# A change to a kernel

A Trainium2 kernel in raw Bass. Each change is traced through the code before it is run; then its result is given, and at the end why.

## The inputs

The reference program's inputs, by name, type and shape:

~~~text
x: float32 [3125, 64]
src: int32 [100000]
dst: int32 [100000]
edge_attr_32: float32 [100000, 32]
L1_gnn_We: float32 [32, 64]
L1_gnn_be: float32 [64]
L1_gnn_W1: float32 [64, 64]
L1_gnn_b1: float32 [64]
L1_gnn_gamma: float32 [64]
L1_gnn_beta: float32 [64]
L1_gnn_W2: float32 [64, 64]
L1_gnn_b2: float32 [64]
L2_gnn_W: float32 [64, 64]
L2_gnn_b: float32 [64]
L2_gnn_Wr: float32 [64, 64]
L2_gnn_br: float32 [64]
L3_gnn_W: float32 [64, 256]
L3_gnn_att_src: float32 [1, 4, 64]
L3_gnn_att_dst: float32 [1, 4, 64]
L3_gnn_bias: float32 [64]
~~~

## The kernel

This version passes the check below. Parts that the changes do not touch are left out, as marked.

~~~python
from contextlib import ExitStack
import concourse.bass as bass
from concourse import mybir
ALU = mybir.AluOpType
ACT = mybir.ActivationFunctionType
AX = mybir.AxisListType.X
F32 = mybir.dt.float32
F16 = mybir.dt.float16
BF16 = mybir.dt.bfloat16
I32 = mybir.dt.int32
P = 128
LO = 2048.0
class Count:
    def __init__(self, eng, sem):
        self.eng, self.sem, self.n, self.base = eng, sem, 0, 0
    def add(self, ins):
        ins.then_inc(self.sem, 1)
        self.n += 1
        return ins
    def here(self):
        self.eng.wait_ge(self.sem, self.base + self.n)
    def loop(self, i, per):
        self.base, self.n0, self.per = i * per, self.n, per
    def end(self, times):
        assert self.n - self.n0 == self.per, (self.n - self.n0, self.per)
        self.base, self.n = 0, self.n0 + self.per * times
def gnn_kernel(nc, x, dst, edges, We, be, W1, b1, gamma, beta, W2, b2, Wl, bl, Wr, br, Wg, att_s, att_d, bias_g, out):
    N, D = x.shape
    E = dst.shape[0]
    DE = edges.shape[1] - 2
    T = -(-N // P)
    W = 13
    K = 4
    WG = 11
    G = 22
    SLOT = P * K
    NW = W * WG * G
    ROW = 160
    R = E // ROW
    NC = WG * K
    KEY = T * W
    EC = DE + 2
    H = att_s.shape[1]
    TP = T * P
    BL = [(t, min(4, T - t)) for t in range(0, T, 4)]
    NB = len(BL)
    HOPS = 10
    EPS = 1e-5
    LAST = N - (T - 1) * P
    XS = 256.0
    S1 = D + 1
    RB = 6
    NG = 5
    NT = T // NG
    BANKS = ((0, 3, 2, 4, 5), (1, 0, 3, 2, 4), (5, 1, 0, 3, 2), (4, 5, 1, 0, 2), (3, 4, 5, 1, 2))
    EARLY = 15
    SEED = float(0x5F3759DF)
    RING = 3
    SLOTS = 2
    PART = ((0, 0, 6), (1, 2, 6), (1, 6, 13), (2, 5, 13), (3, 9, 13))
    NODES = ((0, 6), (2, 13), (5, 13), (9, 13))
    WIDE = [(T * (b_ - a_) + 1) // 2 * 2 for a_, b_ in NODES]
    OK = [sum(WIDE[:k]) for k in range(K + 1)]
    UNITS = ((0, 3), (3, 6), (6, 9), (9, WG))
    U = 3
    NU = len(UNITS)
    GE = 125
    GC = E // GE
    BIG = 3e38
    GS = H * D + H
    WIDEST = 16.0
    STEEP = 2.0 ** 40
    MOST = 2048.0
    with ExitStack() as ctx:
        def sb(name, shape, dt):
            return ctx.enter_context(nc.sbuf_tensor(name, shape, dt))
        def ps(name, shape, dt=F32):
            return ctx.enter_context(nc.psum_tensor(name, shape, dt))
        def sem(name):
            return ctx.enter_context(nc.semaphore(name))
        starts_d = nc.dram_tensor("starts_d", (256,), I32)
        C = sb("C", [P, T, TP], F16)
# ... lines 83 to 109 left out
        with ExitStack() as built:
            def bb(name, shape, dt):
                return built.enter_context(nc.sbuf_tensor(name, shape, dt))
            iota_p = bb("iota_p", [P, P], F16)
            iota_key = bb("iota_key", [P, OK[K]], F16)
            iota_j = bb("iota_j", [P, W, 2], F16)
            iota_t = bb("iota_t", [P, T, 2], F16)
            woff = bb("woff", [P, WG, K], F32)
            with ExitStack() as search:
                def tb(name, shape, dt):
                    return search.enter_context(nc.sbuf_tensor(name, shape, dt))
# ... lines 121 to 126 left out
                st_i = tb("st_i", [P, 2], I32)
            raw = bb("raw", [P, 2, WG, K, EC], I32)
            ohp = bb("ohp", [P, SLOTS * U, K, P], F16)
            ohk = bb("ohk", [P, SLOTS * U, OK[K]], F16)
            ohj = bb("ohj", [P, 2, W, NC], F16)
            oht = bb("oht", [P, 2, T, NC], F16)
            eahl = bb("eahl", [P, NC, 2 * DE + 1], F16)
            ki = bb("ki", [P, 2, WG, K], I32)
            key2 = bb("key2", [P, 2, WG, K, 2], F16)
            pl2 = bb("pl2", [P, 2, WG, K, 2], F16)
            dl16 = bb("dl16", [P, WG, K], F16)
            kt1 = bb("kt1", [P, WG, K], F16)
            tv16 = bb("tv16", [P, WG, K], F16)
        xs = sb("xs", [P, T, D], F32)
        with ExitStack() as layers:
            def lb(name, shape, dt):
                return layers.enter_context(nc.sbuf_tensor(name, shape, dt))
            GH = lb("GH", [P, 2, T, 2 * D], F16)
            plo = lb("plo", [P, 2, 4, D], F32)
            S = lb("S", [P, 2, 4, D], F32)
            V = lb("V", [P, 2, 4, D], F32)
# ... lines 148 to 152 left out
        F = sb("F", [P, T, 4 * S1], F16)
        FN = sb("FN", [P, T, 2 * S1], F16)
# ... lines 155 to 183 left out
        def gb(n, dt):
            a = place[0]
            place[0] += n * (1 if dt == F16 else 2)
            place[0] += place[0] % 2
            v_ = Cs[:, a:a + n * (1 if dt == F16 else 2)]
            return v_ if dt == F16 else v_.bitcast(dt)
# ... lines 190 to 217 left out
        gh_d = nc.dram_tensor("gh_d", (TP, 2 * D), F16).ap()
        ts_d = nc.dram_tensor("ts_d", (TP, GS), F32).ap()
        td_d = nc.dram_tensor("td_d", (TP, 2 * H), F32).ap()
# ... lines 221 to 234 left out
        s_rows = sem("s_rows")
        s_start = sem("s_start")
        s_startd = sem("s_startd")
        s_startrow = sem("s_startrow")
        s_raw = [sem(f"s_raw{i}") for i in range(2)]
        s_ki = sem("s_ki")
        s_kt = sem("s_kt")
        s_pl = sem("s_pl")
        s_ohj = sem("s_ohj")
        s_oht = sem("s_oht")
        s_oh = sem("s_oh")
        s_deg = sem("s_deg")
        s_ohused = sem("s_ohused")
        s_evict = sem("s_evict")
        s_chk = sem("s_chk")
        s_chks = sem("s_chks")
        s_wsq = sem("s_wsq")
        s_flag = sem("s_flag")
        s_wsqs = sem("s_wsqs")
# ... lines 254 to 260 left out
        AGO = WG
        HALVES = ((0, 6), (6, WG))
        def back(w):
            return RING if w >= RING else max(k for k in range(WG) if k % RING == w) * -1 + WG + w
        def attrs(par, w0, w1_):
            return raw[:, par].bitcast(F32).rearrange("p w k c -> p (w k) c")[:, w0 * K:w1_ * K, 2:]
        def by_act(h, b, t):
            return t % 10 != 8 if h == H - 1 or b in (0, NG - 1) else t % 5 != 3
        def steps(h, b, t):
            return sum(by_act(h_, b_, t_) for h_ in range(H) for b_ in range(NG) for t_ in range(T) if (h_, b_, t_) <= (h, b, t))
        def pairs_of(t0):
            return F[:, t0:t0 + NT, :].rearrange("p t (e l c) -> p (t e) l c", e=2, l=2)
        def unit(h, b, t):
            return (h * NG + b) * T + t
        TURN = {}
# ... lines 276 to 279 left out
        def before(h, b, j):
            mine = TURN[h, b, j]
            same = [n_ for (h_, b_, j_), n_ in TURN.items() if BANKS[b_][j_] == BANKS[b][j] and n_ < mine]
            return max(same) + 1 if same else 0
        def gathered(kk, i=None):
            return (g_gath[2 + (kk - 8) // 4], (kk - 8) % 4) if i is None else (g_gath[kk], i)
# ... lines 286 to 372 left out
        s_degacc = sem("s_degacc")
        s_hi = sem("s_hi")
        s_dif = sem("s_dif")
        s_lo = sem("s_lo")
        s_v = sem("s_v")
        s_g = sem("s_g")
# ... lines 379 to 381 left out
        def _(sp):
# ... lines 383 to 387 left out
            sp.wait_ge(s_startrow, 16)
            def load_half(g, par, half):
                w0, w1_ = HALVES[half]
                _, begins = nc.values_load_multi_w_load_instructions(
                    starts_row[0:1, bass.ds(g * WG + w0, w1_ - w0)], engines=[mybir.EngineType.SP], min_val=0, max_val=E,
                    skip_runtime_bounds_check_because="the starts are counts, and were held to E on the chip, and SLOT edges to no node follow the last one")
                for w, s in enumerate(begins):
                    sp.dma_start(raw[:, par, w0 + w], edges[bass.ds(s, SLOT), :].rearrange("(k p) c -> p k c", p=P)).then_inc(s_raw[par], 16)
            for g in range(2):
                for half in range(2):
                    load_half(g, g, half)
            with sp.Fori(0, G // 2 - 1) as i:
                for par in range(2):
                    g = i * 2 + (2 + par)
                    for half in range(2):
                        sp.wait_ge(s_lo, i * (2 * NU) + (par * NU + 2 * half + 2))
                        load_half(g, par, half)
            sp.wait_ge(s_degacc, 1)
            sp.wait_ge(s_eaev, G)
            sp.wait_ge(s_xpad, 1)
            sp.dma_start(xs[:, 0:T - 1, :], x[0:(T - 1) * P, :].rearrange("(t p) d -> p t d", p=P)).then_inc(s_x, 16)
            sp.dma_start(xs[0:LAST, T - 1, :], x[(T - 1) * P:N, :]).then_inc(s_x, 16)
            for e, a_ in enumerate((att_s, att_d)):
                sp.dma_start(att[:, e], a_.to_broadcast([P, H, D])).then_inc(s_x, 16)
            sp.wait_ge(s_flag, 1)
            dense = sp.value_load(flag[0:1, 0:1], min_val=0, max_val=1)
            def chunks(scan):
                with sp.Fori(0, GC) as ch:
                    sp.wait_ge(g_done, scan * GC + (ch + 1))
                    sp.dma_start(g_raw[0:GE, :], edges[bass.ds(ch * GE, GE), :]).then_inc(g_load, 16)
# ... lines 418 to 420 left out
            def general_hop(kk, par):
                with sp.If(dense == 0):
                    sp.wait_ge(s_gh, kk * NB + NB)
                    sp.dma_start(gh_d.rearrange("(t p) c -> p t c", p=P), GH[:, par]).then_inc(g_tab, 16)
                    sp.wait_ge(g_tab, kk * 16 + 16)
                    sp.sem_inc(g_pad, 1)
                    chunks(kk + 1)
# ... lines 428 to 458 left out
        def _(pool):
# ... lines 460 to 472 left out
            for k in range(K):
                pool.iota(iota_key[:, OK[k]:OK[k + 1]], pattern=[[1, WIDE[k]]], base=T * NODES[k][0], channel_multiplier=0, allow_small_or_imprecise_dtypes=True).then_inc(s_iota, 1)
            pool.iota(iota_j[:], pattern=[[1, W], [0, 2]], base=0, channel_multiplier=0, allow_small_or_imprecise_dtypes=True).then_inc(s_iota, 1)
            pool.iota(iota_t[:], pattern=[[1, T], [0, 2]], base=1, channel_multiplier=0, allow_small_or_imprecise_dtypes=True).then_inc(s_iota, 1)
            pool.iota(woff[:], pattern=[[W, WG], [0, K]], base=0, channel_multiplier=0, allow_small_or_imprecise_dtypes=True).then_inc(s_iota, 1)
            pool.wait_ge(s_rowidx, 1)
            for b in range(2):
                pool.indirect_dma_start(out=rows_i[:, b, :], out_offset=None, in_=dst.rearrange("(r c) -> r c", c=ROW),
                                        in_offset=bass.IndirectOffsetOnAxis(ap=row_i[:, b:b + 1], axis=0)).then_inc(s_rows, 16)
            pool.memset(C[:, :, NW:TP], 0.0).then_inc(s_iota, 1)
            pool.memset(eaT[0:S1, NW:TP], 0.0).then_inc(s_iota, 1)
            pool.memset(eahl[:, :, 2 * DE:2 * DE + 1], 1.0).then_inc(s_iota, 1)
            pool.wait_ge(s_iota, 12)
            pool.wait_ge(s_degacc, 1)
            pool.wait_ge(s_eaev, G)
            pool.memset(xs[:, T - 1, :], 0.0).then_inc(s_xpad, 1)
            pool.wait_ge(s_x, 64)
            def side(kk, b):
                t0, n = BL[b]
                m = kk * NB + b
                pool.wait_ge(s_xcu, m + (1 + (b == 0)))
                pool.tensor_tensor(xc[:, b % 2, 0:n, :], xs[:, t0:t0 + n, :], nrm[:, 3, t0:t0 + n, None].to_broadcast([P, n, D]), ALU.mult).then_inc(s_xc, 1)
            pool.wait_ge(s_flag, 1)
            dense = pool.value_load(flag[0:1, 0:1], min_val=0, max_val=1)
            def general_consts(done):
                pool.iota(g_iota, pattern=[[1, TP]], base=0, channel_multiplier=0, allow_small_or_imprecise_dtypes=True).then_inc(done, 1)
                pool.iota(g_jid, pattern=[[P, T]], base=0, channel_multiplier=1, allow_small_or_imprecise_dtypes=True).then_inc(done, 1)
                pool.memset(g_zero, 0.0).then_inc(done, 1)
                pool.memset(g_one, 1.0).then_inc(done, 1)
                pool.memset(g_ea, 1.0).then_inc(done, 1)
# ... lines 503 to 505 left out
            def general_hop(kk, which):
                with pool.If(dense == 0):
                    pool.wait_ge(g_tab, kk * 16 + 16)
                    pool.sem_inc(g_pad, 1)
                    with pool.Fori(0, GC) as ch:
                        pool.wait_ge(g_load, (kk + 1) * (16 * GC) + (ch * 16 + 16))
                        pool.sem_inc(g_pad, 1)
                        pool.indirect_dma_start(out=g_rows[0:GE, :], out_offset=None, in_=gh_d,
                                                in_offset=bass.IndirectOffsetOnAxis(ap=g_raw[0:GE, 0:1], axis=0)).then_inc(which[0], 16)
# ... lines 515 to 542 left out
            pool.wait_ge(s_am, 1)
            pool.partition_all_reduce(amax[:, 1, :], amax[:, 0, :], P, bass.bass_isa.ReduceOp.max).then_inc(s_A, 1)
            pool.wait_ge(s_flag3, 1)
            dense3 = pool.value_load(flag[0:1, 1:2], min_val=0, max_val=1)
# ... lines 547 to 565 left out
        def _(act):
# ... lines 567 to 575 left out
            WL = 16 * 16
            act.wait_ge(s_iota, 12)
            def positions(i, k):
                par = k % 2
                act.wait_ge(s_kt, i * 2 + (k + 1))
                act.activation(kt1[:], ki[:, 0], ACT.Identity, bias=onesP[:]).then_inc(s_pl, 1)
                act.wait_ge(s_ki, i * 2 + (k + 1))
                act.activation(pl2[:, par], ki[:, 1, :, :, None].to_broadcast([P, WG, K, 2]), ACT.Copy).then_inc(s_pl, 1)
            def high_attrs(i, k, u):
                w0, w1_ = UNITS[u]
                act.wait_ge(s_raw[k % 2], i * (16 * WG) + 16 * WG * (k // 2 + 1))
                act.activation(eahl[:, w0 * K:w1_ * K, 0:DE], attrs(k % 2, w0, w1_), ACT.Copy).then_inc(s_hi, 1)
            def low_attrs(i, k, u):
                w0, w1_ = UNITS[u]
                act.wait_ge(s_dif, i * (2 * NU) + (k * NU + u + 1))
                act.activation(eahl[:, w0 * K:w1_ * K, DE:2 * DE], attrs(k % 2, w0, w1_), ACT.Copy, scale=LO).then_inc(s_lo, 1)
            def evict(i, par, w):
                wi = i * (2 * WG) + (par * WG + w)
                act.wait_ge(s_ohused, wi + (AGO + 1))
                act.activation(C[:, :, bass.ds(wi * W, W)], pk[w % RING][:, 0:KEY].rearrange("p (j t) -> p t j", t=T), ACT.Copy).then_inc(s_evict, 1)
            def build_group(i, par, more):
                for w in range(WG):
                    evict(i, par, w)
                    if w in (0, 3):
                        low_attrs(i, par, 2 + w // 3)
                    if more and w in (6, 9):
                        low_attrs(i, par + 1, w // 3 - 2)
                    if more and w + 1 in [u_[1] for u_ in UNITS]:
                        high_attrs(i, par + 1, [u_[1] for u_ in UNITS].index(w + 1))
                    if more and w == 4:
                        positions(i, par + 1)
                act.activation(eaT[0:S1, bass.ds((i * 2 + par) * (WG * W), WG * W)], pea[par][0:65, 0:WG * W], ACT.Copy).then_inc(s_eaev, 1)
            positions(0, 0)
            for u in range(NU):
                high_attrs(0, 0, u)
            for u in range(2):
                low_attrs(0, 0, u)
            with act.Fori(0, G // 2 - 1) as i:
                for par in range(2):
                    build_group(i, par, True)
            build_group(G // 2 - 1, 0, True)
            build_group(G // 2 - 1, 1, False)
            def low(kk, b, extra=0):
                t0, n = BL[b]
                act.wait_ge(s_agg, kk * NB + (b + 1))
                if isinstance(kk, int) and kk >= 10:
                    if b >= 2 and kk != 11:
                        act.wait_ge(s_o, (kk - 10) // 2 * NB + b - 1)
                    elif kk == 11 and b < 2:
                        act.wait_ge(s_o, NB)
                    else:
                        act.wait_ge(s_free, kk * NB + NB + b - 1 + (b == 0))
                else:
                    act.wait_ge(s_free, kk * NB + (NB + b - 1 + (b == 0)))
                act.activation(plo[:, b % 2, 0:n, :], bank[:, b, 0:n * 2 * D].rearrange("p (t c) -> p t c", c=2 * D)[:, :, D:2 * D], ACT.Copy, scale=1.0 / LO).then_inc(s_plo, 1)
            def root(m, n):
                act.wait_ge(s_var, m + 1)
                act.activation(sd[:, 0:n], mv[:, 0:n, 1], ACT.Sqrt, bias=eps_c[:]).then_inc(s_sd, 1)
            act.wait_ge(s_dmax, 1)
            act.activation(nrm[:, 0:2, :], nrm[:, 2:4, :], ACT.Sqrt).then_inc(s_dsq, 1)
# ... lines 636 to 644 left out
            def l1_take(b):
                t0, n = BL[b]
                act.wait_ge(s_m7, b + 1)
                act.activation(zT[0:D, b % 2, 0:n * P], bank[0:D, 7, 0:n * P], ACT.Copy).then_inc(s_oT, 1)
            def l1_take2(b):
                t0, n = BL[b]
                act.wait_ge(s_h, b + 1)
                act.activation(eaT[0:D, t0 * P:(t0 + n) * P], bank[0:D, b, 0:n * P], ACT.Identity, bias=vecs[:, 0:1]).then_inc(s_hT, 1)
            for b in range(NB + 2):
                if b < NB:
# ... lines 655 to 659 left out
            act.wait_ge(s_bnv, 1)
            act.activation(bnv[:, 2:3], bnv[:, 1:2], ACT.Sqrt, bias=eps_c[0:D, :]).then_inc(s_bnsd, 1)
            act.wait_ge(s_bn, 1)
            for b, (t0, n) in enumerate(BL):
                act.activation(eaT[0:D, t0 * P:(t0 + n) * P], eaT[0:D, t0 * P:(t0 + n) * P], ACT.Relu, bias=bnv[:, 5:6], scale=bnv[:, 4:5]).then_inc(s_relu, 1)
                if b >= 1:
                    root(NB + b - 1, BL[b - 1][1])
# ... lines 667 to 669 left out
            def l2_take(b):
                n = BL[b][1]
                act.wait_ge(s_m7, NB + b + 1)
                act.activation(zT[:, b % 2, 0:n * P], bank[:, 7, 0:n * P], ACT.Copy).then_inc(s_oT, 1)
            def high_x(b):
                t0, n = BL[b]
                act.wait_ge(s_x3, b + 1)
                act.activation(V[:, b % 2, 0:n, :], xs[:, t0:t0 + n, :], ACT.Copy, scale=LO).then_inc(s_xh, 1)
                act.activation(GH[:, 1, t0:t0 + n, 0:D], xs[:, t0:t0 + n, :], ACT.Copy).then_inc(s_xh, 1)
            def turned(b):
                t0, n = BL[b]
                act.wait_ge(s_xt, b + 1)
                act.activation(xT[:, t0 * P:(t0 + n) * P], bank[:, b, 0:n * P], ACT.Copy).then_inc(s_xT, 1)
# ... lines 683 to 694 left out
            act.wait_ge(s_arg, 1)
            act.activation(ex[:], ex[:], ACT.Exp, scale=1.0 / XS).then_inc(s_exp, 1)
            act.wait_ge(s_flag3, 1)
            dense3 = act.value_load(flag[0:1, 1:2], min_val=0, max_val=1)
            with act.If(dense3 == 1):
                act.activation(small[0:1, 62:63], onesP[0:1, :], ACT.Sigmoid)
                act.wait_ge(s_den, 2)
                def high_f(h, g):
                    gi = h * NG + g
                    t0 = g * NT
                    act.wait_ge(s_vx, gi + 1)
                    if h:
                        act.wait_ge(s_Mu, unit(h - 1, NG - 1, t0 + NT - 1) + 1)
                    act.activation(pairs_of(t0)[:, :, 0, 0:D], Vx.rearrange("p t e d -> p (t e) d"), ACT.Copy, scale=1.0 / LO).then_inc(s_fhi, 1)
                    act.activation(F[:, t0:t0 + NT, :].rearrange("p t (a c) -> p t a c", c=S1)[:, :, :, D],
                                   den[:, :, :, h, t0:t0 + NT].rearrange("p e l t -> p t (e l)"), ACT.Copy).then_inc(s_fhi, 1)
                def take(h, b):
                    act.wait_ge(s_Mu, unit(h, b, T - 1) + 1)
                    act.wait_ge(s_post, h * NG + b)
                    for j in range(NT):
                        t = b * NT + j
                        act.activation(r1[:, j], bank[:, BANKS[b][j], 0:2 * S1], ACT.Identity, scale=ex[:, 1, h, t:t + 1]).then_inc(s_c2, 1)
                def copy_nad(blk):
                    act.wait_ge(s_nad, blk + 1)
                    act.activation(nadS, pnad, ACT.Copy).then_inc(s_nads, 1)
                    act.wait_ge(s_nads, blk + 1)
                for h in range(H):
                    for b in range(NG):
# ... lines 723 to 726 left out
                        for t in range(T):
# ... lines 728 to 736 left out
                            if by_act(h, b, t):
                                if mi >= RB:
                                    act.wait_ge(s_Mu, mi - RB + 1)
                                act.activation(Mr[:, mi % RB, :], nadS, ACT.Sigmoid, bias=steep[:, h, t:t + 1], scale=-STEEP / XS).then_inc(s_step, 1)
                take(H - 1, NG - 1)
                act.activation(small[0:1, 63:64], onesP[0:1, :], ACT.Sqrt)
# ... lines 743 to 753 left out
        def _(v):
# ... lines 755 to 763 left out
            for b in range(2):
                c.add(v.tensor_scalar(fs[:], fb[:], wlo[:, b:b + 1], None, ALU.is_lt, ALU.add, accum_out=cnt[:, b:b + 1]))
                c.here()
            c.add(v.tensor_scalar(cnt[:, 2:4], cnt[:, 0:2], -1.0, 0.0, ALU.add, ALU.max))
            c.here()
            v.tensor_copy(row_i[:], cnt[:, 2:4]).then_inc(s_rowidx, 1)
# ... lines 770 to 776 left out
            c.here()
            c.add(v.tensor_scalar(cnt[:, 0:2], cnt[:, 6:8], float(E), None, ALU.min))
            c.here()
            v.tensor_copy(st_i[:], cnt[:, 0:2]).then_inc(s_start, 1)
            def pairs(ap, n):
                return ap.rearrange("p (n e) -> p n e", e=2)[:, None, :, :].to_broadcast([P, n, ap.shape[1] // 2, 2])
            def along(one_hots, ramp, values):
                n = ramp.shape[1]
                v_ = values.rearrange("p w k -> p (w k)").rearrange("p (m e) -> p m e", e=2)[:, None, :, :].to_broadcast([P, n, NC // 2, 2])
                return v.tensor_tensor(one_hots.rearrange("p n (m e) -> p n m e", e=2), ramp[:, :, None, :].to_broadcast([P, n, NC // 2, 2]), v_, ALU.is_equal)
            def keys(i, k, step):
                par = k % 2
                edge = raw[:, par]
                c.here()
                if step == 0:
                    v.wait_ge(s_raw[par], i * (16 * WG) + 16 * WG * (k // 2 + 1))
                    if k:
                        v.wait_ge(s_pl, i * 4 + 2 * k)
                    v.tensor_scalar(ki[:, 0], edge[:, :, :, 0], 7, None, ALU.arith_shift_right).then_inc(s_kt, 1)
                    c.add(v.tensor_tensor(dl16[:], edge[:, :, :, 1], woff[:], ALU.subtract))
                    v.tensor_scalar(ki[:, 1], edge[:, :, :, 0], 127, None, ALU.bitwise_and).then_inc(s_ki, 1)
                elif step == 1:
                    v.wait_ge(s_kt, i * 2 + (k + 1))
                    c.add(v.scalar_tensor_tensor(key2[:, par], dl16[:, :, :, None].to_broadcast([P, WG, K, 2]), float(T), ki[:, 0, :, :, None].to_broadcast([P, WG, K, 2]), ALU.mult, ALU.add))
                    c.add(v.tensor_scalar(woff[:], woff[:], float(W * WG), None, ALU.add))
                    if k:
                        v.wait_ge(s_ohused, i * (2 * WG) + (k - 1) * WG + AGO)
                    along(ohj[:, par], iota_j[:], dl16[:]).then_inc(s_ohj, 1)
                    v.wait_ge(s_pl, i * 4 + (2 * k + 1))
                    c.add(v.scalar_tensor_tensor(tv16[:], dl16[:], W - 0.5, kt1[:], ALU.is_lt, ALU.mult))
                else:
                    along(oht[:, par], iota_t[:], tv16[:]).then_inc(s_oht, 1)
            def rest(i, k, u):
                w0, w1_ = UNITS[u]
                v.wait_ge(s_hi, i * (2 * NU) + (k * NU + u + 1))
                v.tensor_tensor(attrs(k % 2, w0, w1_), attrs(k % 2, w0, w1_), eahl[:, w0 * K:w1_ * K, 0:DE], ALU.subtract).then_inc(s_dif, 1)
            def build_unit(i, par, u):
                w0, w1_ = UNITS[u]
                n = w1_ - w0
                o = u % SLOTS * U
                v.wait_ge(s_ohused, i * (2 * WG) + (par * WG + AGO + (UNITS[u - SLOTS][1] if u >= SLOTS else UNITS[u + SLOTS][1] - WG)))
                for k in range(K):
                    half = WIDE[k] // 2
                    v.tensor_tensor(ohk[:, o:o + n, OK[k]:OK[k + 1]].rearrange("p w (n e) -> p w n e", e=2), pairs(iota_key[:, OK[k]:OK[k + 1]], n),
                                    key2[:, par, w0:w1_, k, None, :].to_broadcast([P, n, half, 2]), ALU.is_equal)
                v.tensor_tensor(ohp[:, o:o + n].rearrange("p w k (n e) -> p (w k) n e", e=2), pairs(iota_p[:], n * K),
                                pl2[:, par, w0:w1_].rearrange("p w k e -> p (w k) e")[:, :, None, :].to_broadcast([P, n * K, P // 2, 2]), ALU.is_equal).then_inc(s_oh, 1)
            def build_group(i, par, more):
                v.wait_ge(s_pl, i * 4 + (2 * par + 2))
                for u in range(NU):
                    build_unit(i, par, u)
                    if u < 2:
                        rest(i, par, u + 2)
                    elif more:
                        rest(i, par + 1, u - 2)
                    if more and u:
                        keys(i, par + 1, u - 1)
            for step in range(3):
                keys(0, 0, step)
            c.here()
            for u in range(2):
                rest(0, 0, u)
            with v.Fori(0, G // 2 - 1) as i:
                c.loop(i, 2 * 4)
                for par in range(2):
                    build_group(i, par, True)
                c.end(G // 2 - 1)
            build_group(G // 2 - 1, 0, True)
            build_group(G // 2 - 1, 1, False)
            v.wait_ge(s_deg, 1)
            v.tensor_copy(dego[:], pdeg[:, 0:T]).then_inc(s_degacc, 1)
            v.sem_inc(s_free, NB)
            WL = 16 * 16
# ... lines 850 to 853 left out
            c.add(v.tensor_reduce(chk[:, 0:1], bank[:, 7, 0:T], AX, ALU.add))
            c.add(v.tensor_scalar(nrm[:, 3, :], bank[:, 7, 0:T], 1.0, None, ALU.max))
            c.add(v.tensor_copy(wlrT[:], bank[:, 7, P:P + D]))
            c.here()
            c.add(v.tensor_scalar(nrm[:, 2, :], dego[:], 1.0, None, ALU.max))
            c.here()
            c.add(v.tensor_scalar(small[:, 0:T], nrm[:, 3, :], MOST, None, ALU.is_gt))
# ... lines 861 to 875 left out
            def ends(done, n_):
                for e in range(2):
                    last = v.tensor_copy(g_sd[0:GE, e:e + 1], g_raw[0:GE, e:e + 1])
                    last.then_inc(done, 1)
            with v.If(dense == 0):
# ... lines 881 to 899 left out
                v.wait_ge(g_close, 2)
                v.tensor_scalar(nrm[:, 3, :], bank[:, 7, 0:T], 1.0, None, ALU.max).then_inc(g_taken, 1)
                v.tensor_scalar(nrm[:, 2, :], dego[:], 1.0, None, ALU.max).then_inc(g_taken, 1)
                v.wait_ge(g_taken, NB + 3)
            v.sem_inc(s_dmax, 1)
            def general_hop(kk):
                with v.If(dense == 0):
                    with v.Fori(0, GC) as ch:
                        v.wait_ge(g_load, (kk + 1) * (16 * GC) + (ch * 16 + 16))
                        v.wait_ge(g_done, (kk + 1) * GC + (ch + 1))
                        v.tensor_copy(g_sd[0:GE, 1:2], g_raw[0:GE, 1:2]).then_inc(g_vH, 1)
                        v.wait_ge(g_vH, kk * GC + (ch + 1))
                        v.tensor_scalar(g_ohd[0:GE, :], g_iota[0:GE, :], g_sd[0:GE, 1:2], None, ALU.is_equal).then_inc(g_oh, 1)
# ... lines 913 to 925 left out
            def cols(row, t0, n):
                return nrm[:, row, t0:t0 + n, None].to_broadcast([P, n, D])
            def split(src, par, t0, n):
                c.here()
                c.add(v.tensor_scalar(GH[:, par, t0:t0 + n, 0:D], src, 1.0 / LO, None, ALU.mult))
                c.here()
                v.scalar_tensor_tensor(GH[:, par, t0:t0 + n, D:2 * D], GH[:, par, t0:t0 + n, 0:D], -LO, src, ALU.mult, ALU.add).then_inc(s_gh, 1)
# ... lines 933 to 938 left out
            def high(b, n):
                return bank[:, b, 0:n * 2 * D].rearrange("p (t c) -> p t c", c=2 * D)[:, :, 0:D]
            def sums(kk, b, frees):
                t0, n = BL[b]
                v.wait_ge(s_plo, kk * NB + (b + 1))
                c.here()
                ins = v.tensor_tensor(S[:, b % 2, 0:n, :], high(b, n), plo[:, b % 2, 0:n, :], ALU.add)
                if frees:
                    ins.then_inc(s_free, 1)
                    v.wait_ge(s_free, kk * NB + (NB + b + 1))
                else:
                    c.add(ins)
                    c.here()
                return S[:, b % 2, 0:n, :]
            def l0_block(kk, b, par):
                t0, n = BL[b]
                s_ = sums(kk, b, True)
                c.add(v.tensor_tensor(s_, s_, cols(2, t0, n), ALU.mult))
                c.here()
                v.wait_ge(s_xc, kk * NB + (b + 1))
                v.wait_ge(s_gh, kk * NB + (NB + b - 1 + (b == 0)))
                v.tensor_tensor(V[:, b % 2, 0:n, :], s_, xc[:, b % 2, 0:n, :], ALU.add).then_inc(s_xcu, 1)
                v.wait_ge(s_xcu, kk * NB + (b + 3))
                split(V[:, b % 2, 0:n, :], par, t0, n)
# ... lines 963 to 1074 left out
            def low_x(b):
                t0, n = BL[b]
                v.wait_ge(s_xh, 2 * b + 2)
                v.scalar_tensor_tensor(GH[:, 1, t0:t0 + n, D:2 * D], GH[:, 1, t0:t0 + n, 0:D], -LO, V[:, b % 2, 0:n, :], ALU.mult, ALU.add).then_inc(s_xl, 1)
# ... lines 1079 to 1142 left out
                def scaled(h, g):
                    gi = h * NG + g
                    t0 = g * NT
                    v.wait_ge(s_xw, gi + 1)
                    if gi:
                        v.wait_ge(s_F, gi)
                    v.tensor_tensor(Vx, pxw.rearrange("p (t d) -> p t d", d=D)[:, :, None, :].to_broadcast([P, NT, 2, D]),
                                    E2[:, :, h, t0:t0 + NT].rearrange("p e t -> p t e")[:, :, :, None].to_broadcast([P, NT, 2, D]), ALU.mult).then_inc(s_vx, 1)
                def low_f(h, g):
                    gi = h * NG + g
                    t0 = g * NT
                    v.wait_ge(s_fhi, 2 * gi + 2)
                    c.add(v.scalar_tensor_tensor(pairs_of(t0)[:, :, 1, 0:D], pairs_of(t0)[:, :, 0, 0:D], -LO, Vx.rearrange("p t e d -> p (t e) d"), ALU.mult, ALU.add))
                    c.here()
                    v.tensor_scalar(FN[:, t0:t0 + NT, :], F[:, t0:t0 + NT, 2 * S1:4 * S1], -1.0, None, ALU.mult).then_inc(s_F, 1)
                def evicted(h, b):
                    for j in range(NT):
                        t = b * NT + j
                        v.wait_ge(s_c2, TURN[h, b, j] + 1)
                        v.scalar_tensor_tensor(r1[:, j], bank[:, BANKS[b][j], 2 * S1:4 * S1], ex[:, 3, h, t:t + 1], r1[:, j], ALU.mult, ALU.add).then_inc(s_ring, 1)
                def post(h, b):
                    t0 = b * NT
                    v.wait_ge(s_ring, TURN[h, b, NT - 1] + 1)
                    c.add(v.scalar_tensor_tensor(q, r1[:, :, S1:2 * S1], 1.0 / LO, r1[:, :, 0:S1], ALU.mult, ALU.add))
                    c.here()
                    c.add(v.tensor_scalar(rd[:], q[:, :, D], 1e-16 * XS, float(H), ALU.add, ALU.mult))
                    c.here()
                    c.add(v.reciprocal(rd[:], rd[:]))
                    c.here()
                    c.add(v.tensor_tensor(q[:, :, 0:D], q[:, :, 0:D], rd[:, :, None].to_broadcast([P, NT, D]), ALU.mult))
                    c.here()
                    v.tensor_tensor(acc[:, t0:t0 + NT, :], acc[:, t0:t0 + NT, :], q[:, :, 0:D], ALU.add).then_inc(s_post, 1)
# ... lines 1175 to 1248 left out
            with v.Else():
# ... lines 1250 to 1263 left out
                with v.Fori(0, GC) as ch:
# ... lines 1265 to 1271 left out
                    with v.Fori(0, T) as t:
# ... lines 1273 to 1276 left out
                        v.wait_ge(g_vM, ch * (4 * T) + (t * 4 + 3))
                        v.tensor_reduce(g_mx, g_val, AX, ALU.max).then_inc(g_vM, 1)
                        v.wait_ge(g_vM, ch * (4 * T) + (t * 4 + 4))
                        v.tensor_tensor(g_nm[:, bass.ds(t, 1), :], g_nm[:, bass.ds(t, 1), :], g_mx[:, None, :], ALU.max).then_inc(g_vM, 1)
                    v.wait_ge(g_vM, ch * (4 * T) + (4 * T + 1))
                    v.sem_inc(g_mxd, 1)
# ... lines 1283 to 1297 left out
                with v.Fori(0, H) as h:
                    with v.Fori(0, GC) as ch:
# ... lines 1300 to 1306 left out
                        v.wait_ge(g_vT, k_ + 3)
                        v.scalar_tensor_tensor(g_w[0:GE, H:2 * H], g_w[0:GE, 0:H], 0.2, g_w[0:GE, 0:H], ALU.mult, ALU.max).then_inc(g_vT, 1)
                        v.wait_ge(g_vT, k_ + 4)
                        v.tensor_tensor(g_w[0:GE, 2 * H:3 * H], g_w[0:GE, H:2 * H], g_rd[0:GE, 0:H], ALU.subtract).then_inc(g_wa, 1)
# ... lines 1311 to 1318 left out
                    for q_ in range(4):
                        a_, z_ = 7 * q_, min(7 * q_ + 7, T)
                        v.tensor_copy(g_num[:, a_:z_, :], bank[:, q_, 0:(z_ - a_) * S1].rearrange("p (t c) -> p t c", c=S1)).then_inc(g_acc, 1)
                    w_ = g_ws[:, 2, :, bass.ds(h, 1)]
# ... lines 1323 to 1339 left out
        def _(pe):
# ... lines 1341 to 1348 left out
            with pe.Fori(0, G // 2) as i:
                for par in range(2):
                    g = i * 2 + par
                    pe.wait_ge(s_ohj, g + 1)
                    pe.wait_ge(s_oht, g + 1)
                    for w in range(WG):
                        wi = g * WG + w
                        r = w % RING
                        o = w % (SLOTS * U)
                        if w in [u_[0] for u_ in UNITS]:
                            u = [u_[0] for u_ in UNITS].index(w)
                            pe.wait_ge(s_lo, g * NU + (u + 1))
                            pe.wait_ge(s_oh, g * NU + (u + 1))
                        pe.wait_ge(s_evict, wi + (1 + AGO - back(w)))
                        if w == 0:
                            pe.matmul(pea[par][0:65, 0:3 * (TP - NW)].rearrange("p (a j) -> p a j", a=3), ident16[:, 0:65], C[:, 0:3, NW:TP], start=True, stop=False)
                        for q_, (k, j0, j1) in enumerate(PART):
                            a_ = OK[k] + T * (j0 - NODES[k][0])
                            pe.matmul(pk[r][:, T * j0:T * j1], ohp[:, o, k], ohk[:, o, a_:a_ + T * (j1 - j0)], start=q_ == 0, stop=q_ == len(PART) - 1)
                        for k, (j0, j1) in enumerate(NODES):
                            ch = w * K + k
                            pe.matmul(pdeg[:, 0:T], ohp[:, o, k], oht[:, par, :, ch], start=False, stop=False)
                            last = pe.matmul(pea[par][0:65, w * W + j0:w * W + j1], eahl[:, ch, :], ohj[:, par, j0:j1, ch], start=False, stop=w == WG - 1 and k == K - 1)
                        last.then_inc(s_ohused, 1)
            pe.matmul(pdeg[:, 0:T], ident16[:], C[:, 0, NW:NW + T], start=False, stop=True).then_inc(s_deg, 1)
            WL = 16 * 16
# ... lines 1375 to 1385 left out
            def zeros(banks, cols_, start, sem_=None):
                for b_ in banks:
                    last = pe.matmul(bank[:, b_, 0:cols_], g_zero[0:1, 0:P], g_zero[0:1, 0:cols_], start=start, stop=not start)
                    if sem_ is not None:
                        last.then_inc(sem_, 1)
                return last
# ... lines 1392 to 1445 left out
            def squares(b):
                if b == 3:
                    pe.wait_ge(s_wsq, 1)
                    pe.matmul(bank[0:1, 7, 0:GS + H], onesP[0:D, :], wsq[0:D, :], start=True, stop=True).then_inc(s_wsqs, 1)
# ... lines 1450 to 1454 left out
            def l1_sum(b):
                t0, n = BL[b]
                pe.wait_ge(s_o, b + 1)
                if b >= 1:
                    pe.wait_ge(s_oT, b)
                pe.matmul(bank[0:D, 7, 0:n * P], weS[:], eaT[0:S1, t0 * P:(t0 + n) * P], start=True, stop=False)
                for j in range(n):
                    last = pe.matmul(bank[0:D, 7, j * P:(j + 1) * P], z[:, b % 2, j, 0:D], ident[:], start=False, stop=j == n - 1)
                last.then_inc(s_m7, 1)
            def l1_up(b):
                t0, n = BL[b]
                pe.wait_ge(s_oT, b + 1)
                pe.matmul(bank[0:D, b, 0:n * P], w1[:], zT[0:D, b % 2, 0:n * P], start=True, stop=True).then_inc(s_h, 1)
            def after1(b):
                if b >= 1:
                    l1_sum(b - 1)
                if b >= 2:
                    l1_up(b - 2)
# ... lines 1473 to 1483 left out
            def l2_turn(b):
                n = BL[b][1]
                pe.wait_ge(s_o, NB + b + 1)
                pe.wait_ge(s_xc, 9 * NB + b + 1)
                pe.wait_ge(s_oT, NB + b)
                for j in range(n):
                    last = pe.matmul(bank[:, 7, j * P:(j + 1) * P], z[:, b % 2, j, :], ident[:], start=j == 0, stop=j == n - 1)
                last.then_inc(s_m7, 1)
            def l2_down(b):
                n = BL[b][1]
                pe.wait_ge(s_oT, NB + b + 1)
                for j in range(n):
                    last = pe.matmul(bank[:, b, j * D:(j + 1) * D], zT[:, b % 2, j * P:(j + 1) * P], wlrT[:], start=j == 0, stop=j == n - 1)
                last.then_inc(s_y, 1)
            def l3_turn(b):
                t0, n = BL[b]
                pe.wait_ge(s_xl, b + 1)
                for j in range(n):
                    last = pe.matmul(bank[:, b, j * P:(j + 1) * P], GH[:, 1, t0 + j, :], ident16[:], start=j == 0, stop=j == n - 1)
                last.then_inc(s_xt, 1)
            def after2(b):
                if b >= 1:
                    l2_turn(b - 1)
                if b >= 2:
                    l2_down(b - 2)
                if b >= 4:
                    l3_turn(b - 4)
# ... lines 1511 to 1528 left out
                def xw(h, g, blk):
                    gi = h * NG + g
                    if gi:
                        pe.wait_ge(s_vx, gi)
                    pe.wait_ge(s_nads, blk + 1)
                    for j in range(NT):
                        for e in range(2):
                            last = pe.matmul(pxw[:, j * D:(j + 1) * D], xT[:, (g * NT + j) * P:(g * NT + j + 1) * P], whl[:, e, h * D:(h + 1) * D], start=j == 0 and e == 0, stop=j == NT - 1 and e == 1)
                    last.then_inc(s_xw, 1)
                def nad(h, b):
                    for a_, z_ in ((0, 4 * P), (4 * P, NG * P)):
                        for e in range(2):
                            last = pe.matmul(pnad[:, a_:z_], nad_w[:, h, e, :], xT[:, b * NT * P + a_:b * NT * P + z_], start=e == 0, stop=e == 1)
                    last.then_inc(s_nad, 1)
                def plain(k, t_, t, start):
                    pe.matmul(bank[:, k, 2 * S1:4 * S1], C[:, t, t_ * P:(t_ + 1) * P], FN[:, t, :], start=start, stop=False)
                def masked(k, mi, j, t, a_, z_, start):
                    return pe.matmul(bank[:, k, a_:z_], Mr[:, mi % RB, j * P:(j + 1) * P], F[:, t, a_:z_], start=start, stop=t == T - 1)
# ... lines 1547 to 1625 left out
_INS = ["L1_gnn_We", "L1_gnn_be", "L1_gnn_W1", "L1_gnn_b1", "L1_gnn_gamma", "L1_gnn_beta", "L1_gnn_W2", "L1_gnn_b2",
        "L2_gnn_W", "L2_gnn_b", "L2_gnn_Wr", "L2_gnn_br", "L3_gnn_W", "L3_gnn_att_src", "L3_gnn_att_dst", "L3_gnn_bias"]
_OUTS = [((3125, 64), "float32")]
def kernel(**inputs):
# ... lines 1630 to 1638 left out
    after = _np.zeros((512, packed["edges"].shape[1]), packed["edges"].dtype)
# ... lines 1640 to 1642 left out
    for name, a in packed.items():
        arrays[f"in_{name}_dram"] = a
        args.append(nc.dram_tensor(f"in_{name}_dram", a.shape, _mybir.dt.from_np(a.dtype), kind="ExternalInput").ap())
    for i, (shape, dtype) in enumerate(_OUTS):
        dt = _mybir.dt.from_np(_np.dtype(dtype))
        args.append(nc.dram_tensor(f"out_{i}_dram", shape, dt, kind="ExternalOutput").ap())
# ... lines 1649 to 1653 left out
~~~

## The check

Each version is built for the chip and then run in the instruction-level simulator with its race detector on. The run must end, and the outputs must be finite and agree with the reference within bounds. A version can fail by a data race, a semaphore race, a deadlock, NaN or inf, wrong values, a read of memory that it has not written, or a refusal by the build. The simulator fills memory that was never written with NaN and refuses most reads of bytes that still belong to an earlier tile.

## Change 1, to the kernel above

~~~diff
--- before.py
+++ after.py
@@ -1,3 +1,4 @@
+import math
 from contextlib import ExitStack
 import concourse.bass as bass
 from concourse import mybir
@@ -64,6 +65,10 @@
     UNITS = ((0, 3), (3, 6), (6, 9), (9, WG))
     U = 3
     NU = len(UNITS)
+    BELL = (0, 2)
+    STRETCH = 8.0
+    ONE = (math.log(2.0 / math.sqrt(math.pi))) ** 0.5 - 1.7e-4
+    FAR = 1000.0
     GE = 125
     GC = E // GE
     BIG = 3e38
@@ -133,6 +138,9 @@
             eahl = bb("eahl", [P, NC, 2 * DE + 1], F16)
             ki = bb("ki", [P, 2, WG, K], I32)
             key2 = bb("key2", [P, 2, WG, K, 2], F16)
+            key1 = bb("key1", [P, 2, WG], F16)
+            bell = bb("bell", [P, 2, WG], F32)
+            peak = bb("peak", [P, 1], F32)
             pl2 = bb("pl2", [P, 2, WG, K, 2], F16)
             dl16 = bb("dl16", [P, WG, K], F16)
             kt1 = bb("kt1", [P, WG, K], F16)
@@ -241,6 +249,10 @@
         s_kt = sem("s_kt")
         s_pl = sem("s_pl")
         s_ohj = sem("s_ohj")
+        s_bias = sem("s_bias")
+        s_key1 = sem("s_key1")
+        s_bell = sem("s_bell")
+        s_peak = sem("s_peak")
         s_oht = sem("s_oht")
         s_oh = sem("s_oh")
         s_deg = sem("s_deg")
@@ -400,7 +412,7 @@
                 for par in range(2):
                     g = i * 2 + (2 + par)
                     for half in range(2):
-                        sp.wait_ge(s_lo, i * (2 * NU) + (par * NU + 2 * half + 2))
+                        sp.wait_ge(s_lo, i * 4 + (par * 2 + half + 1))
                         load_half(g, par, half)
             sp.wait_ge(s_degacc, 1)
             sp.wait_ge(s_eaev, G)
@@ -482,6 +494,7 @@
             pool.memset(C[:, :, NW:TP], 0.0).then_inc(s_iota, 1)
             pool.memset(eaT[0:S1, NW:TP], 0.0).then_inc(s_iota, 1)
             pool.memset(eahl[:, :, 2 * DE:2 * DE + 1], 1.0).then_inc(s_iota, 1)
+            pool.memset(peak[:], ONE).then_inc(s_peak, 1)
             pool.wait_ge(s_iota, 12)
             pool.wait_ge(s_degacc, 1)
             pool.wait_ge(s_eaev, G)
@@ -582,34 +595,48 @@
                 act.wait_ge(s_ki, i * 2 + (k + 1))
                 act.activation(pl2[:, par], ki[:, 1, :, :, None].to_broadcast([P, WG, K, 2]), ACT.Copy).then_inc(s_pl, 1)
             def high_attrs(i, k, u):
-                w0, w1_ = UNITS[u]
+                w0, w1_ = HALVES[u]
                 act.wait_ge(s_raw[k % 2], i * (16 * WG) + 16 * WG * (k // 2 + 1))
                 act.activation(eahl[:, w0 * K:w1_ * K, 0:DE], attrs(k % 2, w0, w1_), ACT.Copy).then_inc(s_hi, 1)
             def low_attrs(i, k, u):
-                w0, w1_ = UNITS[u]
-                act.wait_ge(s_dif, i * (2 * NU) + (k * NU + u + 1))
+                w0, w1_ = HALVES[u]
+                act.wait_ge(s_dif, i * 4 + (k * 2 + u + 1))
                 act.activation(eahl[:, w0 * K:w1_ * K, DE:2 * DE], attrs(k % 2, w0, w1_), ACT.Copy, scale=LO).then_inc(s_lo, 1)
             def evict(i, par, w):
                 wi = i * (2 * WG) + (par * WG + w)
                 act.wait_ge(s_ohused, wi + (AGO + 1))
                 act.activation(C[:, :, bass.ds(wi * W, W)], pk[w % RING][:, 0:KEY].rearrange("p (j t) -> p t j", t=T), ACT.Copy).then_inc(s_evict, 1)
+            def bells(i, k, u):
+                w0, w1_ = UNITS[u]
+                if u == 0:
+                    act.wait_ge(s_key1, i * 2 + (k + 1))
+                    act.activation(bell[:, k % 2], key1[:, k % 2], ACT.Identity, bias=peak[:], scale=STRETCH).then_inc(s_bias, 1)
+                    act.wait_ge(s_bias, i * 2 + (k + 1))
+                for w in range(w0, w1_):
+                    last = act.activation(ohk[:, w % (SLOTS * U), OK[1]:OK[2]], iota_key[:, OK[1]:OK[2]], ACT.Ln, bias=bell[:, k % 2, w:w + 1], scale=-STRETCH)
+                last.then_inc(s_bell, 1)
             def build_group(i, par, more):
                 for w in range(WG):
                     evict(i, par, w)
-                    if w in (0, 3):
-                        low_attrs(i, par, 2 + w // 3)
-                    if more and w in (6, 9):
-                        low_attrs(i, par + 1, w // 3 - 2)
-                    if more and w + 1 in [u_[1] for u_ in UNITS]:
-                        high_attrs(i, par + 1, [u_[1] for u_ in UNITS].index(w + 1))
+                    if w == 2:
+                        bells(i, par, 2)
+                    if more and w == 8:
+                        bells(i, par + 1, 0)
+                    if w == 0:
+                        low_attrs(i, par, 1)
+                    if more and w == 9:
+                        low_attrs(i, par + 1, 0)
+                    if more and w in (5, 10):
+                        high_attrs(i, par + 1, w // 10)
                     if more and w == 4:
                         positions(i, par + 1)
                 act.activation(eaT[0:S1, bass.ds((i * 2 + par) * (WG * W), WG * W)], pea[par][0:65, 0:WG * W], ACT.Copy).then_inc(s_eaev, 1)
+            act.wait_ge(s_peak, 1)
             positions(0, 0)
-            for u in range(NU):
+            for u in range(2):
                 high_attrs(0, 0, u)
-            for u in range(2):
-                low_attrs(0, 0, u)
+            low_attrs(0, 0, 0)
+            bells(0, 0, 0)
             with act.Fori(0, G // 2 - 1) as i:
                 for par in range(2):
                     build_group(i, par, True)
@@ -799,6 +826,10 @@
                     v.wait_ge(s_kt, i * 2 + (k + 1))
                     c.add(v.scalar_tensor_tensor(key2[:, par], dl16[:, :, :, None].to_broadcast([P, WG, K, 2]), float(T), ki[:, 0, :, :, None].to_broadcast([P, WG, K, 2]), ALU.mult, ALU.add))
                     c.add(v.tensor_scalar(woff[:], woff[:], float(W * WG), None, ALU.add))
+                    c.here()
+                    if k >= 2:
+                        v.wait_ge(s_bias, i * 2 + (k - 1))
+                    v.tensor_scalar(key1[:, par], key2[:, par, :, 1, 0], FAR, -FAR, ALU.min, ALU.max).then_inc(s_key1, 1)
                     if k:
                         v.wait_ge(s_ohused, i * (2 * WG) + (k - 1) * WG + AGO)
                     along(ohj[:, par], iota_j[:], dl16[:]).then_inc(s_ohj, 1)
@@ -807,8 +838,8 @@
                 else:
                     along(oht[:, par], iota_t[:], tv16[:]).then_inc(s_oht, 1)
             def rest(i, k, u):
-                w0, w1_ = UNITS[u]
-                v.wait_ge(s_hi, i * (2 * NU) + (k * NU + u + 1))
+                w0, w1_ = HALVES[u]
+                v.wait_ge(s_hi, i * 4 + (k * 2 + u + 1))
                 v.tensor_tensor(attrs(k % 2, w0, w1_), attrs(k % 2, w0, w1_), eahl[:, w0 * K:w1_ * K, 0:DE], ALU.subtract).then_inc(s_dif, 1)
             def build_unit(i, par, u):
                 w0, w1_ = UNITS[u]
@@ -816,6 +847,8 @@
                 o = u % SLOTS * U
                 v.wait_ge(s_ohused, i * (2 * WG) + (par * WG + AGO + (UNITS[u - SLOTS][1] if u >= SLOTS else UNITS[u + SLOTS][1] - WG)))
                 for k in range(K):
+                    if k == 1 and u in BELL:
+                        continue
                     half = WIDE[k] // 2
                     v.tensor_tensor(ohk[:, o:o + n, OK[k]:OK[k + 1]].rearrange("p w (n e) -> p w n e", e=2), pairs(iota_key[:, OK[k]:OK[k + 1]], n),
                                     key2[:, par, w0:w1_, k, None, :].to_broadcast([P, n, half, 2]), ALU.is_equal)
@@ -825,17 +858,16 @@
                 v.wait_ge(s_pl, i * 4 + (2 * par + 2))
                 for u in range(NU):
                     build_unit(i, par, u)
-                    if u < 2:
-                        rest(i, par, u + 2)
-                    elif more:
-                        rest(i, par + 1, u - 2)
+                    if u == 0:
+                        rest(i, par, 1)
+                    elif more and u == 3:
+                        rest(i, par + 1, 0)
                     if more and u:
                         keys(i, par + 1, u - 1)
             for step in range(3):
                 keys(0, 0, step)
             c.here()
-            for u in range(2):
-                rest(0, 0, u)
+            rest(0, 0, 0)
             with v.Fori(0, G // 2 - 1) as i:
                 c.loop(i, 2 * 4)
                 for par in range(2):
@@ -1357,8 +1389,10 @@
                         o = w % (SLOTS * U)
                         if w in [u_[0] for u_ in UNITS]:
                             u = [u_[0] for u_ in UNITS].index(w)
-                            pe.wait_ge(s_lo, g * NU + (u + 1))
+                            pe.wait_ge(s_lo, g * 2 + (1 + (u >= 2)))
                             pe.wait_ge(s_oh, g * NU + (u + 1))
+                            if u in BELL:
+                                pe.wait_ge(s_bell, g * len(BELL) + (BELL.index(u) + 1))
                         pe.wait_ge(s_evict, wi + (1 + AGO - back(w)))
                         if w == 0:
                             pe.matmul(pea[par][0:65, 0:3 * (TP - NW)].rearrange("p (a j) -> p a j", a=3), ident16[:, 0:65], C[:, 0:3, NW:TP], start=True, stop=False)
~~~

### Trace

1. The hunks, in order.
- `import math`; constants `BELL = (0, 2)`, `STRETCH = 8.0`, `ONE`, `FAR = 1000.0`.
- Buffers `key1` [P,2,WG] F16, `bell` [P,2,WG] F32, `peak` [P,1] F32.
- Semaphores `s_bias`, `s_key1`, `s_bell`, `s_peak`.
- SP: the reload wait on `s_lo` goes from 2*NU to 4 per pair of groups.
- Pool: a memset of `peak`.
- ACT: `high_attrs`/`low_attrs` work on `HALVES`; a new `bells` writes `ohk[:, slot, OK[1]:OK[2]]` with `ACT.Ln`; `build_group` and the prologue are rearranged.
- DVE: `key1` in keys step 1; `rest` by halves; `build_unit` skips k == 1 for u in (0, 2); `rest` calls are moved.
- PE: the `s_lo` wait goes by half, and `s_bell` waits are added.

2. Does `s_lo` still count? `low_attrs` runs once in the prologue for (0,0,0), then per group (par,1) at w=0 and (par+1,0) at w=9. That is 2 per group, in the order half 0, half 1. SP for group 2i+2+par waits for `i*4 + par*2 + half + 1`: i=0, par=0 gives 1, then 2; par=1 gives 3, 4; i=9, par=1 gives 39, 40. These name the two halves of the group whose `raw` is overwritten. PE at g=0 waits for 1 at u=0,1 (windows 0..5, half 0 is (0,6)) and for 2 at u=2,3. At g=21 it waits for 43 and 44, and the total is 44. The counts close.

3. Can SP overwrite edge ids that keys step 0 still reads? `low_attrs(.., 0)` for a group is at ACT w=9 of the group before. ACT passed `positions` at w=4, which waits for `s_kt` and `s_ki`. The `dl16` read is counted in `c`, and step 1 begins with `c.here()` before DVE reaches `rest(i, par + 1, 0)` at u=3, whose `s_dif` ACT waits for. All three readers finish before `s_lo` rises.

4. `s_hi` and `s_dif`: the prologue gives `s_hi` 1, 2; `high_attrs` follows at w=5 (5//10 = 0) and w=10 (10//10 = 1). `rest(i,0,1)` waits for i*4+2, `rest(i,1,0)` for i*4+3. At i=0 the first is met by the prologue and the second by w=5. Overwriting `eahl` windows 0..5 at w=5 comes after `evict(5)`, whose wait `wi + (AGO + 1)` means PE has finished window 5; half 1 comes after `evict(10)`. The low part for the next group at w=9 overwrites windows 0..5, also finished. No overwrite hazard there.

5. Is `ohk` free when `bells` writes? Unit 2 is windows 6, 7, 8, slots 0, 1, 2, last read by windows 0, 1, 2; the call comes at w=2 after `evict(2)`. Unit 0 of the next group uses slots 0, 1, 2, last read by windows 6, 7, 8; the call comes at w=8 after `evict(8)`. DVE writes the other columns of these slots, since `if k == 1 and u in BELL: continue` leaves OK[1]:OK[2] alone. PE waits for `g*2+1` at u=0 and `g*2+2` at u=2; `s_bell` gets 1 in the prologue, then unit 2 and the next unit 0. The last group needs 44 and gets 44.

6. `key1` and `bell`: `key1` is written after `c.here()`, which covers `key2`. Step 0 still adds one and step 1 three to `c`, so 4 per group and 8 per iteration match `c.loop(i, 2 * 4)`. For k=2 the wait `s_bias >= i*2+1` covers group 2i's reader of the same half. For k=1 there is no such wait: can group 2i-1's `bells` still be reading `key1[:, 1]`? Before this write `build_unit(i, 0, 2)` waited for `s_ohused` into group 2i; PE reached that only past the `s_bell` waits of group 2i-1, and `s_bias` precedes those on ACT. It is ordered through PE. `bell` is read after ACT's own wait on `s_bias`, and `peak` after `s_peak`.

7. A cycle? ACT at w=8 waits for `s_key1` of the next group, written by DVE in `keys` after unit 2. Unit 2 needs window 2 finished, and step 1's `s_bias` wait names an older group. Its later wait on `s_pl` is met by `positions` at w=4. PE window 9 needs `s_oh` of unit 3, after that same step, and ACT serves window 4 without waiting on unit 3. ACT at w=2 needs a bias already made. The chain moves forward in every group.

8. Operand legality: `bell` is a [P,1] F32 slice used as bias, the output is F16 in SBUF, and `key1` is F16 in SBUF. The new buffers take 44 + 88 + 4 bytes a partition, which is small.

9. What value does `bells` produce? By the Trainium skill's page "ScalarE: Activation LUTs" an ACTIVATE computes `func(scale * in + bias)`. First the bias: `ACT.Identity, bias=peak[:], scale=STRETCH` gives 8*key + ONE. Then `ACT.Ln, bias=bell[...], scale=-STRETCH` gives Ln(8*(key - iota) + ONE). ONE = sqrt(ln(2/sqrt(pi))) - 1.7e-4; ln(1.12838) = 0.1208, whose root is about 0.3475. That is the point where (2/sqrt(pi))*exp(-x*x) equals 1, so the operand suits a bell curve that is 1 at a match and vanishes 8 away. The code applies a logarithm.

10. Numbers for the columns of k=1: `iota_key` there runs from T*2 = 50 (T = 25, from N = 3125) to 50 + 276 - 1 = 325. Take a key of 100. At iota 100, Ln(0.347) = -1.06, where 1 is needed. At iota 50, Ln(400.3) = 5.99, where 0 is needed. At iota 101 the argument is -7.65, and at 325 about -1800. The logarithm of a negative number is NaN. Every edge with a key below 325 has such columns; only a key of 325 or more, clipped to FAR or not, escapes.

11. Does something remove it? PE reads these columns through PART entries `(1, 2, 6)` and `(1, 6, 13)`: `pe.matmul(pk[r][:, T * j0:T * j1], ohp[:, o, k], ohk[...])`. The sum runs over the 128 edges, and 0 * NaN is NaN, so one such edge spoils its column for all output rows. `evict` copies `pk` to `C`, which later aggregations multiply. Window 0 of group 0 already has this in the prologue `bells(0, 0, 0)`. The decision on `dense` is partly left out, but the NaN is in `ohk`, PSUM and `C` before any flag is read.

12. Weighing: waits, counts and slot reuse close, so no race or deadlock is expected ahead of it. The fault that is met first, on every schedule, is the Ln of negative arguments in `bells`. Should the logarithm be modelled as finite for negative inputs, the values would still be far from a one-hot and come out wrong. The forecast is NaN on the way, with wrong values as the lesser alternative.

Verdict before the run: it produces NaN or inf (chance of passing: 3 in 100).

### Result

The version produced NaN or inf.

~~~text
NonfiniteError: dt.float16@iota_key_set+150:[[726, 128], [1, 276]]_acted has 23722 nan elements, 67.1478713768116%
~~~

## Trying a fix

Steps 9 to 11 found it: offset 150 is `OK[1]`, 276 is `WIDE[1]`, and 23722 of 128 * 276 `Ln` results are NaN. A repair needs an even peak; `Square`, then `Exp`, gives one in the same columns, with a counted wait between them.

~~~diff
--- before.py
+++ after.py
@@ -67,6 +67,7 @@
     NU = len(UNITS)
     BELL = (0, 2)
-    STRETCH = 8.0
-    ONE = (math.log(2.0 / math.sqrt(math.pi))) ** 0.5 - 1.7e-4
+    STRETCH = 0.125
+    BEND = 1280.0
+    ONE = 0.0
     FAR = 1000.0
     GE = 125
@@ -253,4 +254,5 @@
         s_key1 = sem("s_key1")
         s_bell = sem("s_bell")
+        s_far = sem("s_far")
         s_peak = sem("s_peak")
         s_oht = sem("s_oht")
@@ -614,5 +616,9 @@
                     act.wait_ge(s_bias, i * 2 + (k + 1))
                 for w in range(w0, w1_):
-                    last = act.activation(ohk[:, w % (SLOTS * U), OK[1]:OK[2]], iota_key[:, OK[1]:OK[2]], ACT.Ln, bias=bell[:, k % 2, w:w + 1], scale=-STRETCH)
+                    last = act.activation(ohk[:, w % (SLOTS * U), OK[1]:OK[2]], iota_key[:, OK[1]:OK[2]], ACT.Square, bias=bell[:, k % 2, w:w + 1], scale=-STRETCH)
+                last.then_inc(s_far, 1)
+                act.wait_ge(s_far, i * 4 + (k * 2 + BELL.index(u) + 1))
+                for w in range(w0, w1_):
+                    last = act.activation(ohk[:, w % (SLOTS * U), OK[1]:OK[2]], ohk[:, w % (SLOTS * U), OK[1]:OK[2]], ACT.Exp, scale=-BEND)
                 last.then_inc(s_bell, 1)
             def build_group(i, par, more):
~~~

A match gives Square 0 and Exp 1. One key away gives 1/64, so Exp(-20), which rounds to 0 in F16. The farthest pair, 1325 apart, squares to about 27400 and stays inside F16. `s_far` rises twice per group, in the order of the waits, and `s_bell` still follows the final values. Risks are the extra semaphore and a fault elsewhere that the NaN hid; both weigh little, since the printed counts close. Chance of passing: 83 in 100.

The patched version passed the check.

The run confirms that the patched version ends within the bounds under the race detector; it was not run on a chip. The patch cures the fault and keeps the one-hot work on ACT for units 0 and 2. It gives up the single pass: each such window takes a second activation, and ACT waits on `s_far` between the passes. With `ONE = 0.0`, `peak` adds nothing, and `import math` serves no printed line.

## Why change 1 failed

The deciding rule is that the check refuses a non-finite activation result, taken together with `func(scale * in + bias)` from the Trainium skill's page "ScalarE: Activation LUTs". Before the change `ALU.is_equal` on DVE wrote these columns, an exact 0 or 1 for any key. A chip would be harmed anyway: a match yields about -1.06 and a mismatch up to several units, never a one-hot (not run).

The trace in hindsight. The forecast was right, and by the real cause. Step 10 decided it, after step 9 had found the formula and noticed that ONE suits a bell curve.

Step 11's path through PE, `pk` and `C` was not reached, since the run stopped at the activation. It also mentions the `dense` decision, which is partly left out, without resting on it. The early stop did not test the counts of `s_lo`, `s_bell` and `s_bias` in steps 2, 5 and 6. The patched version keeps those counts and passed, which supports steps 2 to 7 as far as the simulator can show.

To carry over. When a comparison is replaced by an activation used as a one-hot, evaluate the function at a match, on both sides next to it and at both ends of the ramp, and check that each argument lies in the function's domain.
